# A change to a kernel

A Trainium2 kernel in raw Bass. Each change is traced through the code before it is run; then its result is given, and at the end why.

## The inputs

From the reference program:

~~~python
kernel_name = 'mk_adj_seq_d2_adj_r2_1f9991'
~~~

The reference program's inputs, by name, type and shape:

~~~text
x: float32 [16, 512, 256]
adj: int32 [16, 512, 512]
L0_gnn_Wq: float32 [2, 128, 256]
L0_gnn_bq: float32 [2, 128]
L0_gnn_Wk: float32 [2, 128, 256]
L0_gnn_bk: float32 [2, 128]
L0_gnn_Wc: float32 [2, 256, 256]
L0_gnn_ln_g: float32 [2, 256]
L0_gnn_ln_b: float32 [2, 256]
L1_gnn_Wq: float32 [256, 256]
L1_gnn_bq: float32 [256]
L1_gnn_Wk: float32 [256, 256]
L1_gnn_bk: float32 [256]
L1_gnn_Wv: float32 [256, 256]
L1_gnn_bv: float32 [256]
L1_gnn_Wo: float32 [256, 256]
L1_gnn_bo: float32 [256]
L1_gnn_gamma: float32 [256]
L1_gnn_beta: float32 [256]
~~~

## The kernel

This version passes the check below. Parts that the changes do not touch are left out, as marked.

~~~python
from contextlib import ExitStack
import concourse.bass as bass
from concourse import mybir
P = 128
NB, N, D = 16, 512, 256
F = 128
H, HD = 8, 32
NT = N // P
DC = D // P
LN_EPS = 1e-5
L0_SCALE = float(F) ** -0.5
L1_SCALE = float(HD) ** -0.5
MASKED = -1e30
ALL_MASKED = 1e28
BIG = 3e38
LOOP_SLOTS = [("H", 2, "i"), ("L", 1, "i+1"), ("H", 3, "i"), ("H", 4, "i"), ("H", 5, "i"), ("L", 0, "i+2"),
              ("H", 6, "i"), ("H", 7, "i"), ("H", 0, "i+1"), ("H", 1, "i+1")]
LOOPS = NB - 2
TAIL_SLOTS = ([("H", 2, "i"), ("L", 1, "i+1")] + [("H", h, "i") for h in range(3, 8)]
              + [("H", h, "i+1") for h in range(8)])
AHEAD = 3
LOOP_JOBS = [
    ("V", 1, "i", 0, (0, 1)), ("X", 0, "i+2", 0, (2, 2)), ("QK", 1, "i+2", 0, (4, 5)),
    ("AV", 0, "i+1", 1, (6, 7, 8, 9)), ("R", None, "i", 0, (11,)), ("OG", 1, "i", 0, (11, 13, 14)),
    ("N", None, "i+1", 1, (11,)), ("X2", 0, "i+1", 0, (14, 14)),
    ("XW", 0, "i+2", 0, (16, 17)), ("QH", 0, "i+1", 0, (19, 20)),
    ("AV", 1, "i+2", 0, (22, 23, 24, 25)), ("N", None, "i+2", 0, (27,)), ("QH", 0, "i+1", 1, (27, 28)),
    ("R", None, "i", 1, (31,)), ("OG", 0, "i", 1, (31, 33, 34)),
    ("X", 1, "i+2", 1, (30, 30)), ("QK", 1, "i+2", 1, (32, 33)), ("XW", 1, "i+2", 1, (35, 36)),
    ("WO", 0, "i", 0, (37, 38)),
]
PRO_BLOCKS = [
    ([("L", 0, 0)], [("X", 0, 0, 0), ("QK", 1, 0, 0)],
     [("XW", 0, 0, 0, (0, 0)), ("W", 1, 0, 0, (1,)), ("AV", 0, 0, 0, (2, 3, 3, 3)), ("N", None, 0, 0, (3,))]),
    ([("L", 1, 0)], [("X", 1, 0, 1), ("QK", 0, 0, 1)],
     [("XW", 1, 0, 1, (0, 0)), ("X", 0, 1, 0, (1, 1)), ("QK", 1, 1, 0, (2, 2)),
      ("AV", 0, 0, 1, (2, 3, 3, 3)), ("XW", 1, 1, 0, (3, 3)), ("N", None, 0, 1, (3,))]),
    ([("L", 0, 1)], [],
     [("X2", 0, 0, 0, (0, 0)), ("QH", 1, 0, 0, (1, 1)), ("QH", 0, 0, 1, (2, 2)),
      ("AV", 1, 1, 0, (2, 3, 3, 3)), ("N", None, 1, 0, (3,))]),
    ([("H", 0, 0), ("H", 1, 0)], [],
     [("X", 0, 1, 1, (0, 0)), ("QK", 0, 1, 1, (2, 3)), ("XW", 1, 1, 1, (4, 5))]),
]
TAIL_JOBS = [
    ("V", 1, "i", 0, (0, 1)),
    ("AV", 0, "i+1", 1, (6, 7, 8, 9)), ("R", None, "i", 0, (11,)), ("OG", 1, "i", 0, (11, 13, 14)),
    ("N", None, "i+1", 1, (11,)), ("X2", 0, "i+1", 0, (13, 13)),
    ("QH", 0, "i+1", 0, (15, 16)), ("QH", 0, "i+1", 1, (18, 19)),
    ("R", None, "i", 1, (27,)), ("OG", 1, "i", 1, (27, 29, 30)),
    ("V", 0, "i+1", 0, (31, 32)), ("WO", 1, "i", 0, (33, 34)),
    ("R", None, "i+1", 0, (43,)), ("OG", 0, "i+1", 0, (43, 45, 46)),
    ("R", None, "i+1", 1, (58,)), ("OG", 0, "i+1", 1, (59, 59, 59)), ("WO", 1, "i+1", 0, (59, 59)),
]
PARTS = {"AV": 4, "OG": 3, "R": 1, "N": 1, "W": 1}
DVE_TILES, LAST_DVE_TILES = (3,), (1, 3)
def graph_attention(nc, x, adj, l0, l1, out):
    fp32, fp16, bf16, i32 = mybir.dt.float32, mybir.dt.float16, mybir.dt.bfloat16, mybir.dt.int32
    fp32r = mybir.dt.float32r
    ALU, ACT = mybir.AluOpType, mybir.ActivationFunctionType
    x_v = x.rearrange("b (t p) d -> b p t d", p=P)
    adj_v = adj.rearrange("b (t p) k -> b p t k", p=P)
    out_v = out.rearrange("b (t p) d -> b p t d", p=P)
    ctx = ExitStack()
    with ctx:
        def sb(name, shape, dt=fp32):
            return ctx.enter_context(nc.sbuf_tensor(name, shape, dt))
        def sem(name):
            return ctx.enter_context(nc.semaphore(name))
# ... lines 69 to 71 left out
        wq1 = sb("wq1", [P, 2, DC, D], fp32r)
        wk1 = sb("wk1", [P, 2, DC, D], fp32r)
        wv1 = sb("wv1", [P, 2, DC, D], fp32r)
        wo1 = sb("wo1", [P, DC, D])
        bq0 = sb("bq0", [P, 2])
        bk0 = sb("bk0", [P, 2])
        bq1 = sb("bq1", [P, DC])
        bk1 = sb("bk1", [P, DC])
        gain_c = sb("gain_c", [P, 2, DC])
        shift_c = sb("shift_c", [P, 2, DC])
        bx1 = sb("bx1", [P, D])
        bv1 = sb("bv1", [P, D])
        bo1 = sb("bo1", [P, D])
        gain = sb("gain", [P, 3, D])
        shift = sb("shift", [P, 3, D])
# ... lines 87 to 109 left out
        y_f = sb("y_f", [P, NT, D])
# ... lines 111 to 123 left out
        minus_mean = {s: sb(f"minus_mean_{s}", [P, NT]) for s in "LF"}
        var_eps = {s: sb(f"var_eps_{s}", [P, NT]) for s in "LF"}
        rstd = {s: sb(f"rstd_{s}", [P, NT]) for s in "LF"}
        raw_flat = pt_h[:].rearrange("p h t n -> p (h t n)")
        raw, at = {}, 0
# ... lines 129 to 132 left out
        ps_s = [ctx.enter_context(nc.psum_tensor(f"ps_s{n}", [P, N], fp32)) for n in range(2)]
        ps_t = [ctx.enter_context(nc.psum_tensor(f"ps_t{n}", [P, NT, P], fp32)) for n in range(2)]
        ps_j = [[ctx.enter_context(nc.psum_tensor(f"ps_j{a}{h}", [P, N], fp32)) for h in range(2)]
                for a in range(2)]
        bounce = nc.dram_tensor("bounce", [DC, 4, HD, 4, N], fp16).ap()
        weights_in = sem("weights_in")
        ident_zero, ident_in, half_in = sem("ident_zero"), sem("ident_in"), sem("half_in")
        x_in, adj_in = sem("x_in"), sem("adj_in")
        mask0_ready, mask1_ready = sem("mask0_ready"), sem("mask1_ready")
        maskh_ready = [sem(f"maskh{r}_ready") for r in range(NT)]
        scores_done, masked, exps = sem("scores_done"), sem("masked"), sem("exps")
        transposed, copied_act, copied_dve = sem("transposed"), sem("copied_act"), sem("copied_dve")
        done = {j: sem(f"{j}_done") for j in
                ("X", "QK", "AV", "XW", "X2", "Q", "K", "V", "O", "RB", "WO")}
        xt_hi, qk_hi, xt2_hi = sem("xt_hi"), sem("qk_hi"), sem("xt2_hi")
        xt_ready, qk_ready, xw_ready = sem("xt_ready"), sem("qk_ready"), sem("xw_ready")
        xt2_ready, v_ready = sem("xt2_ready"), sem("v_ready")
        weights0_in, wide_ready = sem("weights0_in"), sem("wide_ready")
        bias_sums, bias_ready = sem("bias_sums"), sem("bias_ready")
        scaled, weights_hi, weights_ready = sem("scaled"), sem("weights_hi"), sem("weights_ready")
        hi_ready = {j: sem(f"{j}_hi_ready") for j in "QK"}
        lo_ready = {j: sem(f"{j}_lo_ready") for j in "QK"}
        bounced = [sem(f"bounced{c}") for c in range(DC)]
        stacked = [sem(f"stacked{c}") for c in range(DC)]
        rinv_ready, r_l_ready = sem("rinv_ready"), sem("r_l_ready")
        sum_f_ready, r_h_ready, r_wide_ready = sem("sum_f_ready"), sem("r_h_ready"), sem("r_wide_ready")
        rb_ready, ot_ready = sem("rb_ready"), sem("ot_ready")
        y_ready = {s: sem(f"y_ready_{s}") for s in "LF"}
        stats_ready = {s: sem(f"stats_ready_{s}") for s in "LF"}
        aggregated = {s: sem(f"aggregated_{s}") for s in "LF"}
        moments_ready = {s: sem(f"moments_ready_{s}") for s in "LF"}
        rstd_ready = {s: sem(f"rstd_ready_{s}") for s in "LF"}
        normed = {s: sem(f"normed_{s}") for s in "LF"}
        gained = {s: sem(f"gained_{s}") for s in "LF"}
        ln_done = {s: sem(f"ln_done_{s}") for s in "LF"}
        xres_ready, out_stored = sem("xres_ready"), sem("out_stored")
        waits_passed = sem("waits_passed")
        FIRST = 2
        N_WEIGHTS0_IN = 3 + 2
        N_WEIGHTS_IN = 4 + 4 + 2 + 2 * 3
        def slots_before(i):
            return sum(len(slots) for slots, _, _ in PRO_BLOCKS) + len(LOOP_SLOTS) * i
        LAST_SLOTS = slots_before(LOOPS) + len(TAIL_SLOTS) - H
        def by_dve(q, r):
            return r in (LAST_DVE_TILES if isinstance(q, int) and q >= LAST_SLOTS else DVE_TILES)
        def copied(q, r):
            mine = [t for t in range(NT) if by_dve(q, t) == by_dve(q, r)]
            before = q * (len(DVE_TILES) if by_dve(q, r) else NT - len(DVE_TILES))
            if isinstance(q, int) and q >= LAST_SLOTS:
                more = (q - LAST_SLOTS) * (len(LAST_DVE_TILES) - len(DVE_TILES))
                before += more if by_dve(q, r) else -more
            return copied_dve if by_dve(q, r) else copied_act, before + mine.index(r) + 1
        def early(count, n):
            return isinstance(count, int) and count < n
        def settle(eng):
            eng.sem_inc(waits_passed, 1)
        def program(walk, loop):
            q, last = 0, []
            for n, (slots, pre, jobs) in enumerate(PRO_BLOCKS):
                after = ("H", 2, 0) if n == len(PRO_BLOCKS) - 1 else None
                walk(block(q, slots, pre=pre, jobs=jobs, last=last, after=after))
                q += len(slots)
                last += [row[:4] for row in (*pre, *jobs)]
            def named(rows, i):
                graph_of = {"i": i, "i+1": i + 1, "i+2": i + 2}
                return [tuple(graph_of.get(v, v) if isinstance(v, str) else v for v in row) for row in rows]
            def before_loop_body(i):
                return [("WO", 0, i - 1, 0), ("XW", 1, i + 1, 1)]
            with loop(0, LOOPS) as i:
                walk(block(slots_before(i), named(LOOP_SLOTS, i), jobs=named(LOOP_JOBS, i),
                           last=before_loop_body(i), before=True, after=("H", 2, i + 1)))
            i = LOOPS
            walk(block(slots_before(i), named(TAIL_SLOTS, i), jobs=named(TAIL_JOBS, i),
                       last=before_loop_body(i), before=True))
        class block:
            def __init__(self, q0, slots, pre=(), jobs=(), last=(), before=False, after=None):
                self.q0, self.slots, self.before, self.after = q0, slots, before, after
                self.n = len(slots) * NT
# ... lines 211 to 220 left out
            def tile(self, k):
                s, r = k // NT, k % NT
                if s < len(self.slots):
                    return (self.q0 + s, r, *self.slots[s])
                return None if self.after is None else (self.q0 + s, r, *self.after)
            def tiles_at(self, k, ahead):
                first = not self.before and k == 0
                ks = range(0 if first else k + ahead, k + ahead + 1)
                return [t for t in map(self.tile, ks) if t is not None]
            def slot_of(self, kind, n, b):
                for s, (kind_, n_, b_) in enumerate(self.slots):
                    same_graph = b is b_ or (isinstance(b, int) and isinstance(b_, int) and b == b_)
                    if (kind_, n_) == (kind, n) and same_graph:
                        return self.q0 + s
                return self.q0 - 1
            def late_jobs(self, k):
                got = list(self.jobs.get(k - 1, ()))
                return got + (list(self.jobs.get(k, ())) if k >= self.n - 1 else [])
        PART_PAIRS = ((0, 0), (0, 1), (1, 0))
        split_weights = [
            [(raw["wq0"][:, l * DC * F:(l + 1) * DC * F], lambda a, l=l: wq0[:, a, l].rearrange("p c f -> p (c f)")),
             (raw["wk0"][:, l * DC * F:(l + 1) * DC * F], lambda a, l=l: wk0[:, a, l].rearrange("p c f -> p (c f)")),
             (raw["wc0"][:, l * DC * D:(l + 1) * DC * D], lambda a, l=l: wc0[:, a, l].rearrange("p c f -> p (c f)"))]
            for l in range(2)]
        split_weights[1] += [
            (raw["wq1"], lambda a: wq1[:, a].rearrange("p c f -> p (c f)")),
            (raw["wk1"], lambda a: wk1[:, a].rearrange("p c f -> p (c f)")),
            (raw["wv1"], lambda a: wv1[:, a].rearrange("p c f -> p (c f)")),
        ]
        blk = ctx.enter_context(nc.Block())
        @blk.sync
        def _(sp):
            sp.dma_start(x0[:], x_v[0]).then_inc(x_in, 16)
            for name, src in (("wq0", l0["Wq"]), ("wk0", l0["Wk"]), ("wc0", l0["Wc"])):
                sp.dma_start(raw[name].rearrange("p (l c f) -> p l c f", l=2, c=DC),
                             src.rearrange("l (c p) f -> p l c f", p=P)).then_inc(weights0_in, 16)
            for dst, src in ((bq0, l0["bq"]), (bk0, l0["bk"])):
                sp.dma_start(dst[:], src).then_inc(weights0_in, 16)
            sp.dma_start(adj_t[:], adj_v[0]).then_inc(adj_in, 16)
            for dst, src in ((raw["wq1"], l1["Wq"]), (raw["wk1"], l1["Wk"]), (raw["wv1"], l1["Wv"]),
                             (wo1[:].rearrange("p c e -> p (c e)"), l1["Wo"])):
                sp.dma_start(dst.rearrange("p (c e) -> p c e", c=DC),
                             src.rearrange("(c p) e -> p c e", p=P)).then_inc(weights_in, 16)
            for dst, src in ((bq1[:], l1["bq"]), (bk1[:], l1["bk"]),
                             (gain_c[:].rearrange("p l c -> p (l c)"), l0["g_c"]),
                             (shift_c[:].rearrange("p l c -> p (l c)"), l0["b_c"])):
                sp.dma_start(dst, src).then_inc(weights_in, 16)
            for dst, src in ((bv1, l1["bv"]), (bo1, l1["bo"])):
                sp.dma_start(dst[:], src.partition_broadcast(P)).then_inc(weights_in, 16)
            for n, (g, s) in enumerate(((l0["g"][0], l0["b"][0]), (l0["g"][1], l0["b"][1]), (l1["g"], l1["b"]))):
                sp.dma_start(gain[:, n], g.partition_broadcast(P)).then_inc(weights_in, 16)
                sp.dma_start(shift[:, n], s.partition_broadcast(P)).then_inc(weights_in, 16)
            def load_adj(b):
                sp.wait_ge(mask0_ready, b)
                settle(sp)
                sp.dma_start(adj_t[:], adj_v[b]).then_inc(adj_in, 16)
            def load_x(b):
                sp.wait_ge(y_ready["L"], 2 * (2 * (b - 1) + 1))
                settle(sp)
                sp.dma_start(x0[:], x_v[b]).then_inc(x_in, 16)
            def copy_mask1(b):
                if not early(b, 1):
                    for r in range(NT):
                        sp.wait_ge(maskh_ready[r], 16 * b)
                        settle(sp)
                sp.wait_ge(mask0_ready, b + 1)
                settle(sp)
                sp.dma_start(mask_a1[:], mask_a0[:]).then_inc(mask1_ready, 16)
            def copy_maskh(b, tiles, each):
                for r in range(NT):
                    sp.wait_ge(masked, tiles + each * (r + 1))
                    settle(sp)
                    sp.wait_ge(mask1_ready, 16 * (b + 1))
                    settle(sp)
                    sp.dma_start(mask_h[:, r], mask_a1[:, r]).then_inc(maskh_ready[r], 16)
            def stack_parts(c, b, tiles):
                for j in "QK":
                    sp.wait_ge(hi_ready[j], DC * b + c + 1)
                    settle(sp)
                    sp.wait_ge(lo_ready[j], DC * b + c + 1)
                    settle(sp)
                sp.dma_start(bounce[c].rearrange("g d a n -> (g d) a n"), parts[:, c]).then_inc(bounced[c], 16)
                sp.wait_ge(bounced[c], 16 * (b + 1))
                settle(sp)
                if not early(tiles, 1):
                    sp.wait_ge(scores_done, tiles)
                    settle(sp)
                for s in range(4):
                    qa, ka = s // 2, 2 + s % 2
                    for dst, a in ((0, qa), (1, ka)):
                        sp.dma_start(stack[HD * s:HD * s + HD, 4 * c:4 * c + 4, dst, :],
                                     bounce[c, :, :, a, :].rearrange("g d n -> d g n")).then_inc(stacked[c], 16)
# ... lines 313 to 322 left out
                load_adj(i + 2)
                stack_parts(0, i + 1, (q0 + 3) * NT)
                copy_maskh(i + 1, (q0 + 7) * NT, 1)
                copy_mask1(i + 2)
                stack_parts(1, i + 1, (q0 + 8) * NT)
            q0 = slots_before(LOOPS)
            stack_parts(0, LOOPS + 1, (q0 + 3) * NT)
            copy_maskh(LOOPS + 1, (q0 + 6) * NT, 1)
            stack_parts(1, LOOPS + 1, (q0 + 7) * NT)
        @blk.gpsimd
        def _(pool):
            pool.memset(ident[:], 1.0).then_inc(ident_zero, 1)
            pool.memset(minus_half[:], -0.5).then_inc(half_in, 1)
            pool.wait_ge(ident_zero, 1)
            pool.affine_select(out=ident[:], in_=ident[:], compare_op=ALU.is_equal, fill=0.0, base=0,
                               pattern=[[-1, P]], channel_multiplier=1).then_inc(ident_in, 1)
            def make_mask(b, tiles):
                pool.wait_ge(adj_in, 16 * (b + 1))
                pool.wait_ge(masked, tiles)
                pool.wait_ge(mask1_ready, 16 * b)
                settle(pool)
                pool.tensor_scalar(mask_a0[:], adj_t[:], 0.0, MASKED, ALU.is_equal, ALU.mult)\
                    .then_inc(mask0_ready, 1)
            def rstd_of(s, c):
                pool.wait_ge(moments_ready[s], c + 1)
                pool.tensor_tensor(rstd[s][:], var_eps[s][:], minus_half[:], ALU.pow).then_inc(rstd_ready[s], 1)
            def gain_and_shift(s, c, y, norm, dst):
                g = gain[:, norm:norm + 1, :].to_broadcast([P, NT, D])
                h = shift[:, norm:norm + 1, :].to_broadcast([P, NT, D])
                pool.tensor_tensor(dst[:], y[:], g, ALU.mult).then_inc(gained[s], 1)
                pool.wait_ge(gained[s], c + 1)
                pool.tensor_tensor(dst[:], dst[:], h, ALU.add).then_inc(ln_done[s], 1)
            def layer_norm_l0(b, l, dst):
                rstd_of("L", 2 * b + l)
                pool.wait_ge(normed["L"], 2 * b + l + 1)
                gain_and_shift("L", 2 * b + l, y_l, l, dst)
            def residual(b):
                pool.wait_ge(ln_done["L"], 2 * b + 2)
                pool.tensor_tensor(y_f[:], x2[:], bo1[:].unsqueeze(1).to_broadcast([P, NT, D]), ALU.add)\
                    .then_inc(xres_ready, 1)
            def finish(b):
                rstd_of("F", b)
                pool.wait_ge(rstd_ready["F"], b + 1)
                settle(pool)
                for t in range(NT):
                    last = pool.tensor_scalar(y_f[:, t], y_f[:, t], minus_mean["F"][:, t:t + 1],
                                              rstd["F"][:, t:t + 1], ALU.add, ALU.mult)
                last.then_inc(normed["F"], 1)
                pool.wait_ge(normed["F"], b + 1)
                gain_and_shift("F", b, y_f, 2, y_f)
                pool.wait_ge(ln_done["F"], b + 1)
                pool.dma_start(out_v[b], y_f[:]).then_inc(out_stored, 16)
                pool.wait_ge(out_stored, 16 * (b + 1))
            pool.wait_ge(weights_in, 16 * N_WEIGHTS_IN)
            layer_norm_l0(0, 0, x1)
            layer_norm_l0(0, 1, x2)
            layer_norm_l0(1, 0, x1)
            with pool.Fori(0, LOOPS) as i:
                residual(i)
                make_mask(i + 2, (slots_before(i) - 2) * NT)
                layer_norm_l0(i + 1, 1, x2)
                layer_norm_l0(i + 2, 0, x1)
                finish(i)
            residual(NB - 2)
            layer_norm_l0(NB - 1, 1, x2)
            finish(NB - 2)
            residual(NB - 1)
            finish(NB - 1)
        @blk.tensor
        def _(pe):
            def bank(pair, half, before):
                name, b, l = before or (None, None, None)
                if name == "W":
                    pe.wait_ge(bias_ready, 1)
                if name == "X":
                    pe.wait_ge(xt_ready, 2 * (2 * b + l) + half + 1)
                if name == "QK":
                    pe.wait_ge(qk_ready, 2 * (2 * b + l) + half + 1)
                if name == "XW":
                    pe.wait_ge(xw_ready, 2 * (2 * b + l) + half + 1)
                if name == "AV":
                    pe.wait_ge(y_ready["L"], 2 * (2 * b + l) + half + 1)
                if name == "X2":
                    pe.wait_ge(xt2_ready, 2 * b + half + 1)
                if name == "QH":
                    pe.wait_ge(lo_ready["QK"[half]], DC * b + l + 1)
                if name == "V":
                    pe.wait_ge(v_ready, 2 * b + half + 1)
                if name == "OG":
                    pe.wait_ge(rb_ready if half else ot_ready, FIRST + 2 * b + l + 1)
                if name == "WO":
                    pe.wait_ge(y_ready["F"], FIRST + 2 * b + half + 1)
                return ps_j[pair][half]
            def scores(q, r, kind, n, b):
# ... lines 417 to 426 left out
                else:
                    if r == 0 and n % 4 == 0:
                        pe.wait_ge(stacked[n // 4], 16 * 8 * (b + 1))
                    pe.matmul(ps_s[r % 2][:], stack[:, n, 0, r * P:(r + 1) * P], stack[:, n, 1, :],
                              start=True, stop=True).then_inc(scores_done, 1)
            def split_product(dst, lhs, rhs):
                terms = [(a, c, e) for e in range(DC) for a, c in PART_PAIRS]
                for n, (a, c, e) in enumerate(terms):
                    last = pe.matmul(dst, lhs(a, e), rhs(c, e), start=n == 0, stop=n == len(terms) - 1)
                return last
            def transposes(q, r, kind, n, b):
                pe.wait_ge(exps, NT * q + r + 1)
                if not early(NT * q + r, 2):
                    pe.wait_ge(*(copied(q, r - 2) if r >= 2 else copied(q - 1, r + 2)))
                for t in range(NT):
                    last = pe.transpose(ps_t[r % 2][:, t], probs[:, r, t * P:(t + 1) * P], ident[:])
                last.then_inc(transposed, 1)
            def job(name, pair, b, l, half, before, blk_):
                L = 2 * b + l
                if name == "W":
                    def shift_through(n, w, c0, shift_n):
                        for c in range(DC):
                            last = pe.matmul(ps_j[pair][1][:, n:n + 1], w(c)[:, c0:c0 + P],
                                             shift_c[:, shift_n, c:c + 1], start=c == 0, stop=c == DC - 1)
                        return last
                    bank(pair, 0, before)
                    bank(pair, 1, before)
                    pe.wait_ge(weights_in, 16 * N_WEIGHTS_IN)
                    pe.wait_ge(wide_ready, 1)
                    for n, w in enumerate((raw["wc0"][:, DC * D:], raw["wv1"])):
                        for c in range(DC):
                            pe.matmul(ps_j[pair][0][:, n * D:(n + 1) * D], shift_wide[:, n, c],
                                      w[:, c * D:(c + 1) * D], start=c == 0, stop=c == DC - 1)
                    for n, raw_n in enumerate(("wq0", "wk0")):
                        shift_through(n, lambda c: raw[raw_n][:, (DC + c) * F:(DC + c + 1) * F], 0, 0)
                    for n, raw_n in enumerate(("wq1", "wk1")):
                        for g in range(DC):
                            last = shift_through(2 + 2 * n + g, lambda c: raw[raw_n][:, c * D:(c + 1) * D], g * P, 1)
                    last.then_inc(bias_sums, 1)
                if name == "X":
                    if l == 0:
                        pe.wait_ge(x_in, 16 * (b + 1))
                    else:
                        pe.wait_ge(normed["L"], 2 * b + 1)
                    src = y_l if l else x0
                    out_bank = bank(pair, half, before)
                    for t in range(NT):
                        last = pe.transpose(out_bank[:, t * P:(t + 1) * P], src[:, t, half * P:(half + 1) * P], ident[:])
                    last.then_inc(done["X"], 1)
                if name == "X2":
                    pe.wait_ge(normed["L"], 2 * b + 2)
                    out_bank = bank(pair, half, before)
                    for t in range(NT):
                        last = pe.transpose(out_bank[:, t * P:(t + 1) * P], y_l[:, t, half * P:(half + 1) * P], ident[:])
                    last.then_inc(done["X2"], 1)
                if name == "QK":
                    pe.wait_ge(xt_ready, 2 * L + 2)
                    if early(L, 2) and half == 0:
                        pe.wait_ge(weights_ready, L + 1)
                    out_bank = bank(pair, half, before)
                    w = (wq0, wk0)[half]
                    last = split_product(out_bank[:], lambda a, c: w[:, a, l, c], lambda a, c: xt[:, a, c])
                    last.then_inc(done["QK"], 1)
                if name == "AV":
                    r = half
# ... lines 492 to 495 left out
                    for t in range(NT):
                        last = pe.matmul(out_bank[:, (r % 2) * D:(r % 2 + 1) * D], pt_l[:, t, r * P:(r + 1) * P],
                                         xw[:, l, t], start=t == 0, stop=t == NT - 1)
                    last.then_inc(done["AV"], 1)
                if name == "XW":
                    pe.wait_ge(xt_ready, 2 * L + 2)
                    out_bank = bank(pair, half, before)
                    for t in range(2):
                        at = (2 * half + t) * P
                        last = split_product(out_bank[:, t * D:(t + 1) * D],
                                             lambda a, c: xt[:, a, c, at:at + P], lambda a, c: wc0[:, a, l, c])
                    last.then_inc(done["XW"], 1)
                if name == "QH":
                    pe.wait_ge(xt2_ready, 2 * b + 2)
                    out_bank = bank(pair, half, before)
                    w = (wq1, wk1)[half]
                    last = split_product(out_bank[:], lambda a, c: w[:, a, c, l * P:(l + 1) * P],
                                         lambda a, c: xt2[:, a, c])
                    last.then_inc(done["QK"[half]], 1)
                if name == "V":
                    pe.wait_ge(xt2_ready, 2 * b + 2)
# ... lines 517 to 553 left out
            def walk(b_):
                for j in b_.pre:
                    job(*j, b_)
                for k in range(b_.n):
# ... lines 558 to 562 left out
                    transposes(*b_.tile(k))
# ... lines 564 to 571 left out
        def _(act):
            def exp(q, r, kind, n, b):
                tile = NT * q + r
                act.wait_ge(masked, tile + 1)
                if not early(tile, 4):
                    act.wait_ge(transposed, tile - 3)
                nm, total = (nm_l, sum_l) if kind == "L" else (nm_h, sum_h)
                act.activation(probs[:, r], masked_s[:, r], ACT.Exp, bias=nm[:, n, r:r + 1], scale=-1.0,
                               accum_out=total[:, n, r:r + 1]).then_inc(exps, 1)
            def copy_tile(q, r, kind, n, b):
                act.wait_ge(transposed, NT * q + r + 1)
                dst = (pt_l if kind == "L" else pt_h[:, n % 4])[:, :, r * P:(r + 1) * P]
                act.activation(dst, ps_t[r % 2][:], ACT.Copy).then_inc(copied_act, 1)
            def job(name, pair, b, l, half, before, blk_):
                L = 2 * b + l
                if pair is None:
                    return
                bank = ps_j[pair][half % 2][:]
                if name == "W":
                    act.wait_ge(scaled, 1)
                    for full, part in split_weights[1]:
                        act.activation(part(0), full, ACT.Copy).then_inc(weights_hi, 1)
                if name == "X":
                    act.wait_ge(done["X"], 2 * L + half + 1)
                    act.activation(xt[:, 0, half], bank, ACT.Copy).then_inc(xt_hi, 1)
                if name == "X2":
                    act.wait_ge(done["X2"], 2 * b + half + 1)
                    act.activation(xt2[:, 0, half], bank, ACT.Copy).then_inc(xt2_hi, 1)
                if name == "QK":
                    act.wait_ge(done["QK"], 2 * L + half + 1)
                    dst, bias = ((qt0, bq0), (kt0, bk0))[half]
                    act.activation(dst[:, 0], bank, ACT.Identity, bias=bias[:, l:l + 1]).then_inc(qk_hi, 1)
                if name == "XW" and l == 0:
                    act.wait_ge(done["XW"], 2 * L + half + 1)
                    act.activation(xw[:, 0, 2 * half:2 * half + 2].rearrange("p t e -> p (t e)"), bank, ACT.Copy)\
                        .then_inc(xw_ready, 1)
                if name == "QH":
                    act.wait_ge(done["QK"[half]], DC * b + l + 1)
                    if not early(b, 1):
                        act.wait_ge(bounced[l], 16 * b)
                    bias = (bq1, bk1)[half]
                    act.activation(parts[:, l, 2 * half], bank, ACT.Identity, bias=bias[:, l:l + 1])\
                        .then_inc(hi_ready["QK"[half]], 1)
                if name == "OG" and half == 2:
                    g = l
                    act.wait_ge(done["RB"], FIRST + 2 * b + g + 1)
                    act.wait_ge(ot_ready, FIRST + 2 * b + g)
                    act.activation(rb[:], ps_j[pair][1][:], ACT.Copy).then_inc(rb_ready, 1)
            def walk(b_):
                for j in b_.pre:
                    job(*j, b_)
                for k in range(b_.n):
                    for t in b_.tiles_at(k, 1):
                        exp(*t)
                    copy_now(b_, k)
                    for j in b_.late_jobs(k):
                        job(*j, b_)
            def copy_now(b_, k):
                t = b_.tile(k)
                if not by_dve(*t[:2]):
                    copy_tile(*t)
            act.sem_inc(rb_ready, FIRST)
            act.wait_ge(weights0_in, 16 * N_WEIGHTS0_IN)
            for full, part in split_weights[0]:
                act.activation(part(0), full, ACT.Copy).then_inc(weights_hi, 1)
            program(walk, act.Fori)
        @blk.vector
        def _(dve):
            def mask(q, r, kind, n, b):
                tile = NT * q + r
                dve.wait_ge(scores_done, tile + 1)
                if not early(tile, 4):
                    dve.wait_ge(exps, tile - 3)
                if kind == "L":
# ... lines 646 to 656 left out
            def copy_tile(q, r, kind, n, b):
                dve.wait_ge(transposed, NT * q + r + 1)
                dst = (pt_l if kind == "L" else pt_h[:, n % 4])[:, :, r * P:(r + 1) * P]
                dve.tensor_copy(dst, ps_t[r % 2][:]).then_inc(copied_dve, 1)
            def statistics(s, c, y, half):
                dve.wait_ge(y_ready[s], (FIRST if s == "F" else 0) + 2 * c + half + 1)
# ... lines 663 to 665 left out
                if half == 1:
# ... lines 667 to 673 left out
                    dve.tensor_scalar(var_eps[s][:], moments[s][:, :, 1], LN_EPS, None, ALU.add)\
                        .then_inc(moments_ready[s], 1)
            def low_part(dst, full, high, ready):
                dve.tensor_tensor(dst, full, high, ALU.subtract).then_inc(ready, 1)
            def low_weights(n):
                for m, (full, part) in enumerate(split_weights[n]):
                    dve.wait_ge(weights_hi, n * len(split_weights[0]) + m + 1)
                    last = dve.tensor_tensor(part(1), full, part(0).bitcast(fp32), ALU.subtract)
                last.then_inc(weights_ready, 1)
            def make_mask(b):
                dve.wait_ge(adj_in, 16 * (b + 1))
                if b:
                    dve.wait_ge(mask1_ready, 16 * b)
                dve.tensor_scalar(mask_a0[:], adj_t[:], 0.0, MASKED, ALU.is_equal, ALU.mult)\
                    .then_inc(mask0_ready, 1)
            def job(name, pair, b, l, half, before, blk_):
                L = 2 * b + l
                if name == "W":
                    dve.wait_ge(weights_in, 16 * N_WEIGHTS_IN)
                    dve.tensor_copy(shift_wide[:], shift_c[:].unsqueeze(3).to_broadcast([P, 2, DC, P]))\
                        .then_inc(wide_ready, 1)
                    dve.wait_ge(bias_sums, 1)
                    sums, wide_sums = ps_j[pair][1], ps_j[pair][0]
                    dve.tensor_tensor(bq0[:, 1:2], bq0[:, 1:2], sums[:, 0:1], ALU.add)
                    dve.tensor_tensor(bk0[:, 1:2], bk0[:, 1:2], sums[:, 1:2], ALU.add)
                    dve.tensor_tensor(bq1[:], bq1[:], sums[:, 2:4], ALU.add)
                    dve.tensor_tensor(bk1[:], bk1[:], sums[:, 4:6], ALU.add)
                    dve.tensor_copy(bx1[:], wide_sums[:, 0:D])
                    dve.tensor_tensor(bv1[:], bv1[:], wide_sums[:, D:2 * D], ALU.add).then_inc(bias_ready, 1)
                    for c in range(DC):
                        for raw_n, width in (("wq0", F), ("wk0", F), ("wc0", D)):
                            w = raw[raw_n][:, (DC + c) * width:(DC + c + 1) * width]
                            dve.tensor_scalar(w, w, gain_c[:, 0, c:c + 1], None, ALU.mult)
                        for raw_n in ("wq1", "wk1", "wv1"):
                            w = raw[raw_n][:, c * D:(c + 1) * D]
                            last = dve.tensor_scalar(w, w, gain_c[:, 1, c:c + 1], None, ALU.mult)
                    last.then_inc(scaled, 1)
                    low_weights(1)
                    return
                if name == "N":
                    dve.wait_ge(rstd_ready["L"], L + 1)
                    for t in range(NT):
                        last = dve.tensor_scalar(y_l[:, t], y_l[:, t], minus_mean["L"][:, t:t + 1],
                                                 rstd["L"][:, t:t + 1], ALU.add, ALU.mult)
                    last.then_inc(normed["L"], 1)
                    return
                if name == "R":
                    g = l
                    G = 2 * b + g
                    dve.wait_ge(exps, NT * (blk_.slot_of("H", 4 * g + 3, b) + 1))
                    heads = slice(4 * g, 4 * g + 4)
                    dve.scalar_tensor_tensor(sum_f[:], nm_h[:, heads], ALL_MASKED, sum_h[:, heads],
                                             ALU.is_lt, ALU.mult).then_inc(sum_f_ready, 1)
                    dve.wait_ge(sum_f_ready, G + 1)
                    dve.reciprocal(r_h[:], sum_f[:]).then_inc(r_h_ready, 1)
# ... lines 729 to 743 left out
                if name == "QK":
                    dve.wait_ge(qk_hi, 2 * L + half + 1)
                    dst, bias = ((qt0, bq0), (kt0, bk0))[half]
                    dve.scalar_tensor_tensor(dst[:, 1], bank, bias[:, l:l + 1], dst[:, 0].bitcast(fp32),
                                             ALU.add, ALU.subtract).then_inc(qk_ready, 1)
                if name == "XW" and l == 1:
                    dve.wait_ge(done["XW"], 2 * L + half + 1)
                    dve.tensor_tensor(xw[:, 1, nts], two, bx1[:].unsqueeze(1).to_broadcast([P, 2, D]), ALU.add)\
                        .then_inc(xw_ready, 1)
                if name == "AV" and half % 2 == 1:
                    if half == 1:
                        dve.wait_ge(done["AV"], NT * L + 2)
                        dve.reciprocal(rinv_l[:], sum_l[:, l]).then_inc(rinv_ready, 1)
                        dve.wait_ge(rinv_ready, L + 1)
                        dve.scalar_tensor_tensor(r_l[:], nm_l[:, l], ALL_MASKED, rinv_l[:], ALU.is_lt,
                                                 ALU.mult).then_inc(r_l_ready, 1)
                        dve.wait_ge(r_l_ready, L + 1)
                        if not early(L, 1):
# ... lines 762 to 764 left out
                        else:
                            dve.wait_ge(ln_done["L"], 2 * b + 1)
                    dve.wait_ge(done["AV"], NT * L + half + 1)
                    src = x1 if l else x0
                    for t in range(2):
# ... lines 770 to 785 left out
                if name == "OG" and half == 2:
                    g = l
                    dve.wait_ge(done["O"], 2 * (2 * b + g + 1))
                    dve.wait_ge(rb_ready, FIRST + 2 * b + g + 1)
                    dve.tensor_tensor(ot[:, g], ps_j[pair][0][:], rb[:], ALU.mult).then_inc(ot_ready, 1)
                if name == "WO":
                    dve.wait_ge(done["WO"], 2 * b + half + 1)
                    dve.wait_ge(xres_ready, b + 1)
                    dve.tensor_tensor(y_f[:, nts], two, y_f[:, nts], ALU.add).then_inc(y_ready["F"], 1)
                    statistics("F", b, y_f, half)
            def walk(b_):
# ... lines 797 to 800 left out
                for k in range(b_.n):
                    for t in b_.tiles_at(k, 2):
                        mask(*t)
                    t = b_.tile(k)
                    if by_dve(*t[:2]):
                        copy_tile(*t)
                    for j in b_.late_jobs(k):
                        job(*j, b_)
            dve.sem_inc(y_ready["F"], FIRST)
            dve.sem_inc(ot_ready, FIRST)
            dve.wait_ge(weights0_in, 16 * N_WEIGHTS0_IN)
            low_weights(0)
            make_mask(0)
            program(walk, dve.Fori)
def kernel(**inputs):
    import numpy as _np
    import concourse.bacc as _bacc
    from concourse import mybir as _mybir
    from concourse.bass_utils import run_bass_kernel_spmd as _run
    nc = _bacc.Bacc("TRN2", target_bir_lowering=False, num_devices=1)
    arrays = {}
    def dram(name, a):
        a = _np.ascontiguousarray(a)
        arrays[name] = a
        return nc.dram_tensor(name, a.shape, _mybir.dt.from_np(a.dtype), kind="ExternalInput").ap()
    def arr(name):
        return _np.asarray(inputs[name])
    x = dram("x_dram", arr("x"))
    adj = dram("adj_dram", arr("adj"))
    l0 = {
        "Wq": dram("l0_wq", arr("L0_gnn_Wq").transpose(0, 2, 1)),
        "Wk": dram("l0_wk", arr("L0_gnn_Wk").transpose(0, 2, 1)),
        "Wc": dram("l0_wc", arr("L0_gnn_Wc").transpose(0, 2, 1)),
        "bq": dram("l0_bq", arr("L0_gnn_bq").T),
        "bk": dram("l0_bk", arr("L0_gnn_bk").T),
        "g": dram("l0_g", arr("L0_gnn_ln_g")),
        "g_c": dram("l0_g_columns", arr("L0_gnn_ln_g").reshape(2 * DC, P).T),
        "b_c": dram("l0_b_columns", arr("L0_gnn_ln_b").reshape(2 * DC, P).T),
        "b": dram("l0_b", arr("L0_gnn_ln_b")),
    }
    l1 = {
        "Wq": dram("l1_wq", arr("L1_gnn_Wq")),
        "Wk": dram("l1_wk", arr("L1_gnn_Wk")),
        "Wv": dram("l1_wv", arr("L1_gnn_Wv")),
        "Wo": dram("l1_wo", arr("L1_gnn_Wo")),
        "bq": dram("l1_bq", arr("L1_gnn_bq").reshape(2, 128).T),
        "bk": dram("l1_bk", arr("L1_gnn_bk").reshape(2, 128).T),
        "bv": dram("l1_bv", arr("L1_gnn_bv")),
        "bo": dram("l1_bo", arr("L1_gnn_bo")),
        "g": dram("l1_g", arr("L1_gnn_gamma")),
        "b": dram("l1_b", arr("L1_gnn_beta")),
    }
    out = nc.dram_tensor("out_dram", arrays["x_dram"].shape, _mybir.dt.float32, kind="ExternalOutput").ap()
    graph_attention(nc, x, adj, l0, l1, out)
    r = _run(nc, [arrays], core_ids=[0])
    return r.results[0]["out_dram"]
~~~

## The check

Each version is built for the chip and then run in the instruction-level simulator with its race detector on. The run must end, and the outputs must be finite and agree with the reference within bounds. A version can fail by a data race, a semaphore race, a deadlock, NaN or inf, wrong values, a read of memory that it has not written, or a refusal by the build. The simulator fills memory that was never written with NaN and refuses most reads of bytes that still belong to an earlier tile. The race detector takes semaphore waits and drains, with what follows from them, as order. Queue order serves between TensorE's matmuls and transposes, except in the row-tile case below; on another engine it does not order a compute instruction's write after an earlier compute instruction's read, whatever the distance. It also counts as data races, when nothing orders them, two engines on one PSUM bank and 32-partition quadrant, reads included; two matmuls from different row tiles of one tiling mode into one bank and quadrant; and two Pool instructions in which different Q7 cores both read or both write the same 16 partitions, the cores being counted from each operand's start partition. A wait on an engine's compute instruction covers its earlier compute instructions. Most reads of SBUF or PSUM bytes last written under another tensor's name are refused, padding included.

## Change 1, to the kernel above

~~~diff
--- before.py
+++ after.py
@@ -30,16 +30,16 @@
     ("WO", 0, "i", 0, (37, 38)),
 ]
 PRO_BLOCKS = [
-    ([("L", 0, 0)], [("X", 0, 0, 0), ("QK", 1, 0, 0)],
-     [("XW", 0, 0, 0, (0, 0)), ("W", 1, 0, 0, (1,)), ("AV", 0, 0, 0, (2, 3, 3, 3)), ("N", None, 0, 0, (3,))]),
+    ([("L", 0, 0)], [("X", 0, 0, 0), ("S", 1, 0, 0), ("QK", 0, 0, 0)],
+     [("XW", 1, 0, 0, (0, 0)), ("W", None, 0, 0, (1,)), ("AV", 0, 0, 0, (2, 3, 3, 3)), ("N", None, 0, 0, (3,))]),
     ([("L", 1, 0)], [("X", 1, 0, 1), ("QK", 0, 0, 1)],
-     [("XW", 1, 0, 1, (0, 0)), ("X", 0, 1, 0, (1, 1)), ("QK", 1, 1, 0, (2, 2)),
-      ("AV", 0, 0, 1, (2, 3, 3, 3)), ("XW", 1, 1, 0, (3, 3)), ("N", None, 0, 1, (3,))]),
+     [("XW", 1, 0, 1, (0, 0)), ("AV", 0, 0, 1, (2, 3, 3, 3)), ("X", 1, 1, 0, (3, 3)), ("N", None, 0, 1, (3,)),
+      ("X2", 0, 0, 0, (3, 3)), ("QK", 1, 1, 0, (3, 3)), ("QH", 0, 0, 0, (3, 3)), ("XW", 1, 1, 0, (3, 3)),
+      ("QH", 0, 0, 1, (3, 3))]),
     ([("L", 0, 1)], [],
-     [("X2", 0, 0, 0, (0, 0)), ("QH", 1, 0, 0, (1, 1)), ("QH", 0, 0, 1, (2, 2)),
-      ("AV", 1, 1, 0, (2, 3, 3, 3)), ("N", None, 1, 0, (3,))]),
+     [("AV", 1, 1, 0, (2, 3, 3, 3)), ("N", None, 1, 0, (3,))]),
     ([("H", 0, 0), ("H", 1, 0)], [],
-     [("X", 0, 1, 1, (0, 0)), ("QK", 0, 1, 1, (2, 3)), ("XW", 1, 1, 1, (4, 5))]),
+     [("X", 1, 1, 1, (0, 0)), ("QK", 0, 1, 1, (2, 3)), ("XW", 1, 1, 1, (4, 5))]),
 ]
 TAIL_JOBS = [
     ("V", 1, "i", 0, (0, 1)),
@@ -51,7 +51,7 @@
     ("R", None, "i+1", 0, (43,)), ("OG", 0, "i+1", 0, (43, 45, 46)),
     ("R", None, "i+1", 1, (58,)), ("OG", 0, "i+1", 1, (59, 59, 59)), ("WO", 1, "i+1", 0, (59, 59)),
 ]
-PARTS = {"AV": 4, "OG": 3, "R": 1, "N": 1, "W": 1}
+PARTS = {"AV": 4, "OG": 3, "R": 1, "N": 1, "S": 1, "W": 1}
 DVE_TILES, LAST_DVE_TILES = (3,), (1, 3)
 def graph_attention(nc, x, adj, l0, l1, out):
     fp32, fp16, bf16, i32 = mybir.dt.float32, mybir.dt.float16, mybir.dt.bfloat16, mybir.dt.int32
@@ -147,7 +147,7 @@
         xt_hi, qk_hi, xt2_hi = sem("xt_hi"), sem("qk_hi"), sem("xt2_hi")
         xt_ready, qk_ready, xw_ready = sem("xt_ready"), sem("qk_ready"), sem("xw_ready")
         xt2_ready, v_ready = sem("xt2_ready"), sem("v_ready")
-        weights0_in, wide_ready = sem("weights0_in"), sem("wide_ready")
+        weights0_in, biases_in, wide_ready = sem("weights0_in"), sem("biases_in"), sem("wide_ready")
         bias_sums, bias_ready = sem("bias_sums"), sem("bias_ready")
         scaled, weights_hi, weights_ready = sem("scaled"), sem("weights_hi"), sem("weights_ready")
         hi_ready = {j: sem(f"{j}_hi_ready") for j in "QK"}
@@ -166,10 +166,12 @@
         gained = {s: sem(f"gained_{s}") for s in "LF"}
         ln_done = {s: sem(f"ln_done_{s}") for s in "LF"}
         xres_ready, out_stored = sem("xres_ready"), sem("out_stored")
+        last_rows, last_stored = sem("last_rows"), sem("last_stored")
         waits_passed = sem("waits_passed")
         FIRST = 2
-        N_WEIGHTS0_IN = 3 + 2
-        N_WEIGHTS_IN = 4 + 4 + 2 + 2 * 3
+        N_WEIGHTS0_IN = 2 + 3 + 3
+        N_BIASES_IN = 5
+        N_WEIGHTS_IN = 2 + 2 * 3
         def slots_before(i):
             return sum(len(slots) for slots, _, _ in PRO_BLOCKS) + len(LOOP_SLOTS) * i
         LAST_SLOTS = slots_before(LOOPS) + len(TAIL_SLOTS) - H
@@ -251,22 +253,21 @@
         @blk.sync
         def _(sp):
             sp.dma_start(x0[:], x_v[0]).then_inc(x_in, 16)
+            for dst, src in ((gain_c[:].rearrange("p l c -> p (l c)"), l0["g_c"]),
+                             (shift_c[:].rearrange("p l c -> p (l c)"), l0["b_c"])):
+                sp.dma_start(dst, src).then_inc(weights0_in, 16)
             for name, src in (("wq0", l0["Wq"]), ("wk0", l0["Wk"]), ("wc0", l0["Wc"])):
                 sp.dma_start(raw[name].rearrange("p (l c f) -> p l c f", l=2, c=DC),
                              src.rearrange("l (c p) f -> p l c f", p=P)).then_inc(weights0_in, 16)
-            for dst, src in ((bq0, l0["bq"]), (bk0, l0["bk"])):
-                sp.dma_start(dst[:], src).then_inc(weights0_in, 16)
+            for name, src in (("wq1", l1["Wq"]), ("wk1", l1["Wk"]), ("wv1", l1["Wv"])):
+                sp.dma_start(raw[name].rearrange("p (c e) -> p c e", c=DC),
+                             src.rearrange("(c p) e -> p c e", p=P)).then_inc(weights0_in, 16)
+            for dst, src in ((bq0, l0["bq"]), (bk0, l0["bk"]), (bq1, l1["bq"]), (bk1, l1["bk"])):
+                sp.dma_start(dst[:], src).then_inc(biases_in, 16)
             sp.dma_start(adj_t[:], adj_v[0]).then_inc(adj_in, 16)
-            for dst, src in ((raw["wq1"], l1["Wq"]), (raw["wk1"], l1["Wk"]), (raw["wv1"], l1["Wv"]),
-                             (wo1[:].rearrange("p c e -> p (c e)"), l1["Wo"])):
-                sp.dma_start(dst.rearrange("p (c e) -> p c e", c=DC),
-                             src.rearrange("(c p) e -> p c e", p=P)).then_inc(weights_in, 16)
-            for dst, src in ((bq1[:], l1["bq"]), (bk1[:], l1["bk"]),
-                             (gain_c[:].rearrange("p l c -> p (l c)"), l0["g_c"]),
-                             (shift_c[:].rearrange("p l c -> p (l c)"), l0["b_c"])):
-                sp.dma_start(dst, src).then_inc(weights_in, 16)
-            for dst, src in ((bv1, l1["bv"]), (bo1, l1["bo"])):
-                sp.dma_start(dst[:], src.partition_broadcast(P)).then_inc(weights_in, 16)
+            sp.dma_start(bv1[:], l1["bv"].partition_broadcast(P)).then_inc(biases_in, 16)
+            sp.dma_start(wo1[:], l1["Wo"].rearrange("(c p) e -> p c e", p=P)).then_inc(weights_in, 16)
+            sp.dma_start(bo1[:], l1["bo"].partition_broadcast(P)).then_inc(weights_in, 16)
             for n, (g, s) in enumerate(((l0["g"][0], l0["b"][0]), (l0["g"][1], l0["b"][1]), (l1["g"], l1["b"]))):
                 sp.dma_start(gain[:, n], g.partition_broadcast(P)).then_inc(weights_in, 16)
                 sp.dma_start(shift[:, n], s.partition_broadcast(P)).then_inc(weights_in, 16)
@@ -329,6 +330,10 @@
             stack_parts(0, LOOPS + 1, (q0 + 3) * NT)
             copy_maskh(LOOPS + 1, (q0 + 6) * NT, 1)
             stack_parts(1, LOOPS + 1, (q0 + 7) * NT)
+            for t in range(NT):
+                sp.wait_ge(last_rows, t + 1)
+                sp.dma_start(out_v[NB - 1][:, t], y_f[:, t]).then_inc(last_stored, 16)
+            sp.wait_ge(last_stored, 16 * NT)
         @blk.gpsimd
         def _(pool):
             pool.memset(ident[:], 1.0).then_inc(ident_zero, 1)
@@ -387,12 +392,12 @@
             layer_norm_l0(NB - 1, 1, x2)
             finish(NB - 2)
             residual(NB - 1)
-            finish(NB - 1)
+            rstd_of("F", NB - 1)
         @blk.tensor
         def _(pe):
             def bank(pair, half, before):
                 name, b, l = before or (None, None, None)
-                if name == "W":
+                if name == "S":
                     pe.wait_ge(bias_ready, 1)
                 if name == "X":
                     pe.wait_ge(xt_ready, 2 * (2 * b + l) + half + 1)
@@ -443,7 +448,7 @@
                 last.then_inc(transposed, 1)
             def job(name, pair, b, l, half, before, blk_):
                 L = 2 * b + l
-                if name == "W":
+                if name == "S":
                     def shift_through(n, w, c0, shift_n):
                         for c in range(DC):
                             last = pe.matmul(ps_j[pair][1][:, n:n + 1], w(c)[:, c0:c0 + P],
@@ -451,7 +456,7 @@
                         return last
                     bank(pair, 0, before)
                     bank(pair, 1, before)
-                    pe.wait_ge(weights_in, 16 * N_WEIGHTS_IN)
+                    pe.wait_ge(weights0_in, 16 * N_WEIGHTS0_IN)
                     pe.wait_ge(wide_ready, 1)
                     for n, w in enumerate((raw["wc0"][:, DC * D:], raw["wv1"])):
                         for c in range(DC):
@@ -474,6 +479,8 @@
                         last = pe.transpose(out_bank[:, t * P:(t + 1) * P], src[:, t, half * P:(half + 1) * P], ident[:])
                     last.then_inc(done["X"], 1)
                 if name == "X2":
+                    if early(b, 1) and half == 0:
+                        pe.wait_ge(weights_in, 16 * N_WEIGHTS_IN)
                     pe.wait_ge(normed["L"], 2 * b + 2)
                     out_bank = bank(pair, half, before)
                     for t in range(NT):
@@ -584,13 +591,18 @@
                 act.activation(dst, ps_t[r % 2][:], ACT.Copy).then_inc(copied_act, 1)
             def job(name, pair, b, l, half, before, blk_):
                 L = 2 * b + l
-                if pair is None:
-                    return
-                bank = ps_j[pair][half % 2][:]
+                if name == "S":
+                    act.wait_ge(weights0_in, 16 * N_WEIGHTS0_IN)
+                    for full, part in split_weights[0]:
+                        act.activation(part(0), full, ACT.Copy).then_inc(weights_hi, 1)
+                    act.wait_ge(biases_in, 16 * N_BIASES_IN)
                 if name == "W":
                     act.wait_ge(scaled, 1)
                     for full, part in split_weights[1]:
                         act.activation(part(0), full, ACT.Copy).then_inc(weights_hi, 1)
+                if pair is None:
+                    return
+                bank = ps_j[pair][half % 2][:]
                 if name == "X":
                     act.wait_ge(done["X"], 2 * L + half + 1)
                     act.activation(xt[:, 0, half], bank, ACT.Copy).then_inc(xt_hi, 1)
@@ -631,9 +643,6 @@
                 if not by_dve(*t[:2]):
                     copy_tile(*t)
             act.sem_inc(rb_ready, FIRST)
-            act.wait_ge(weights0_in, 16 * N_WEIGHTS0_IN)
-            for full, part in split_weights[0]:
-                act.activation(part(0), full, ACT.Copy).then_inc(weights_hi, 1)
             program(walk, act.Fori)
         @blk.vector
         def _(dve):
@@ -688,10 +697,12 @@
                     .then_inc(mask0_ready, 1)
             def job(name, pair, b, l, half, before, blk_):
                 L = 2 * b + l
-                if name == "W":
-                    dve.wait_ge(weights_in, 16 * N_WEIGHTS_IN)
+                if name == "S":
+                    dve.wait_ge(weights0_in, 16 * N_WEIGHTS0_IN)
                     dve.tensor_copy(shift_wide[:], shift_c[:].unsqueeze(3).to_broadcast([P, 2, DC, P]))\
                         .then_inc(wide_ready, 1)
+                    low_weights(0)
+                    dve.wait_ge(biases_in, 16 * N_BIASES_IN)
                     dve.wait_ge(bias_sums, 1)
                     sums, wide_sums = ps_j[pair][1], ps_j[pair][0]
                     dve.tensor_tensor(bq0[:, 1:2], bq0[:, 1:2], sums[:, 0:1], ALU.add)
@@ -700,6 +711,8 @@
                     dve.tensor_tensor(bk1[:], bk1[:], sums[:, 4:6], ALU.add)
                     dve.tensor_copy(bx1[:], wide_sums[:, 0:D])
                     dve.tensor_tensor(bv1[:], bv1[:], wide_sums[:, D:2 * D], ALU.add).then_inc(bias_ready, 1)
+                    make_mask(0)
+                if name == "W":
                     for c in range(DC):
                         for raw_n, width in (("wq0", F), ("wk0", F), ("wc0", D)):
                             w = raw[raw_n][:, (DC + c) * width:(DC + c + 1) * width]
@@ -709,6 +722,7 @@
                             last = dve.tensor_scalar(w, w, gain_c[:, 1, c:c + 1], None, ALU.mult)
                     last.then_inc(scaled, 1)
                     low_weights(1)
+                if name in "SW":
                     return
                 if name == "N":
                     dve.wait_ge(rstd_ready["L"], L + 1)
@@ -808,10 +822,17 @@
                         job(*j, b_)
             dve.sem_inc(y_ready["F"], FIRST)
             dve.sem_inc(ot_ready, FIRST)
-            dve.wait_ge(weights0_in, 16 * N_WEIGHTS0_IN)
-            low_weights(0)
-            make_mask(0)
             program(walk, dve.Fori)
+            dve.wait_ge(weights_in, 16 * N_WEIGHTS_IN)
+            dve.wait_ge(moments_ready["F"], NB)
+            for t in range(NT):
+                dve.scalar_tensor_tensor(y_f[:, t], y_f[:, t], minus_mean["F"][:, t:t + 1], gain[:, 2],
+                                         ALU.add, ALU.mult).then_inc(normed["F"], 1)
+            dve.wait_ge(rstd_ready["F"], NB)
+            for t in range(NT):
+                dve.wait_ge(normed["F"], NB - 1 + t + 1)
+                dve.scalar_tensor_tensor(y_f[:, t], y_f[:, t], rstd["F"][:, t:t + 1], shift[:, 2],
+                                         ALU.mult, ALU.add).then_inc(last_rows, 1)
 def kernel(**inputs):
     import numpy as _np
     import concourse.bacc as _bacc
~~~

### Trace

1. Hunks in order.
   - PRO_BLOCKS: new row "S" on pair 1 in block 0's pre. QK b=0 l=0 moves to pair 0 and XW to pair 1. "W" has pair None. X2, QH 0, QK and XW of graph 1 gather in block 1 at k=3. Block 2 keeps AV and N. Block 3's X moves to pair 1.
   - PARTS gains S.
   - Semaphores biases_in, last_rows and last_stored are new, and the load counts change.
   - SP: loads are reordered, and four row stores are added at the end.
   - Pool: `finish(NB - 1)` becomes `rstd_of("F", NB - 1)`.
   - PE: "W" work becomes "S"; X2 gets a weights_in wait.
   - ACT: split_weights[0] moves into S, and the pair None return moves down.
   - DVE: S and W are split; a final norm of y_f comes after `program`.

2. Do the load counts match?
   - weights0_in: gain_c and shift_c (2), wq0/wk0/wc0 (3), wq1/wk1/wv1 (3) give 8, and the constant is 2+3+3.
   - biases_in: bq0, bk0, bq1, bk1, bv1 give 5.
   - weights_in: wo1, bo1 and six gain/shift give 8, and the constant is 2+6.
   - Every wait is for the full total. The Trainium skill's DMA page says an intermediate value does not tell which bytes landed; none is used. The counts are right.

3. Who covers each loaded tensor now?
   - bo1, gain, shift on Pool: `pool.wait_ge(weights_in, ...)` remains at its start.
   - wo1 on PE: X2 with b=0, half 0 waits weights_in, before any WO.
   - gain_c, shift_c and raw: DVE, ACT and PE each wait weights0_in in S.
   - bq0 and its kin: ACT and DVE wait biases_in in S, before QK. gain[:, 2] and shift[:, 2] on DVE: weights_in is waited after `program`.
   - No reader is left without a wait among the printed lines.

4. Can block 0's pre deadlock?
   - PE: X, then S (weights0_in, wide_ready), increments bias_sums, then QK (xt_ready 2, weights_ready 1).
   - ACT: X, then three copies taking weights_hi to 3, then biases_in, then QK.
   - DVE: X low parts, wide_ready, low_weights(0) waiting weights_hi 1..3 and giving weights_ready 1, then bias_sums, bias_ready, make_mask(0), QK.
   - wide_ready precedes the bias_sums wait, and PE needs nothing later from DVE. No cycle.

5. Does the in-place scaling in W race with readers of raw?
   - PE's reads of raw in S end at bias_sums, which DVE waits for before W.
   - ACT's split_weights[0] and low_weights(0) read columns [0, DC*width), while W writes from DC*width on. The wq1, wk1 and wv1 raws are read by PE only until `scaled`.
   - ACT then waits scaled 1 and raises weights_hi to 4..9; low_weights(1) waits 3+m+1. This also orders DVE's own read after its write. weights_ready becomes 2, which QK L=1 awaits in block 1.
   - raw lies in pt_h, first overwritten by H tile copies in block 3. Those follow transposed, exps and masked of H tiles, and DVE issues those masks after low_weights(1). Closed.

6. bq0: ACT reads column 0 for L=0 while DVE wrote column 1, so the bytes are disjoint. For L=1 the weights_ready 2 wait at PE and done["QK"] order ACT's read. bx1 is read only after done["XW"], and PE had passed bias_ready. bq1 and bk1 follow the same chain.

7. PSUM banks, pair by pair, by the `before` names. How `before` is built is left out; `last` holds rows without a half, which points to one entry per pair.
   - Pair 0: X(0,0), QK(0,0) waits xt_ready half+1, AV(0,0) waits qk_ready, QK(0,1) waits y_ready, AV(0,1) waits qk_ready, X2 waits y_ready 2+half+1, QH l=0 waits xt2_ready, QH l=1 waits lo_ready 1, block 3's QK waits lo_ready 2.
   - Pair 1: S, XW(0,0) waits bias_ready, X(0,1) waits xw_ready, XW(0,1) waits xt_ready, X(1,0) waits xw_ready 2+half+1, QK(1,0) waits xt_ready 4+half+1, XW(1,0) waits qk_ready, AV(1,0) waits xw_ready, X(1,1) waits y_ready 4+half+1, XW(1,1) waits xt_ready.
   - `bank` tests "S" where it tested "W", and no PE path remains for W. At loop entry pair 0 last held QK and pair 1 last XW, as the old rows had it; the first trip's WO wait is FIRST-2+half+1 = half+1, met by the seed. What protects pair 0 there is the scores of ("L",1,1): they need qk_ready, and at AHEAD 3 they are issued at k=1, before X at k=2. All the bank reuse is ordered.

8. Buffers touched by moved jobs.
   - xt: X(1,0) is overwritten by ACT after done["X"], which PE issues after QK(0,1) and XW(0,1).
   - qt0/kt0: QK(1,0) at k=3 comes after all four scores of block 1, since `first` covers tiles 0..3 at k=0 with AHEAD 3.
   - y_l: X2 reads it in block 1 after normed 2; AV(1,0) writes it only after a later done["AV"]. Pool's read is covered by the ln_done waits, some of which are left out.
   - xw[:, 0]: XW(1,0) follows AV(0,0). xt2 and parts take their first writes.

9. Block 1 order at k=3: could PE's X2 wait for a DVE N that waits on something behind X2? N needs rstd_ready 2 from Pool, from DVE statistics in AV half 3, and PE issues AV first. X(1,0) needs x_in 32; load_x(1) waits y_ready 2, reached in block 0. Some SP prologue lines are left out, but X came earlier in block 1 before. The events that SP could await either stay or move earlier. Open only on unseen lines, with nothing pointing to a cycle.

10. ACT's S has pair 1 and falls through with no other name matching; W is handled above the None return. DVE's `name in "SW"` holds only for S and W, since "XW" is not a substring. Nothing stray runs.

11. The ending. Pool: finish(14) raises normed["F"] to 15, waits out_stored, then residual(15), and rstd_of waits moments_ready 16, giving rstd_ready 16.
   - DVE waits moments_ready 16. Its incrementing instruction writes var_eps last in `statistics`, so that wait also covers the statistics reads of y_f before the in-place write.
   - First pass: t=0..3 raises normed to 16..19. Can it meet Pool's wait for 15? Those increments follow xres_ready 16, which follows finish(14), so no.
   - Second pass waits 16+t, i.e. NB-1+t+1, and rstd_ready 16: read after write ordered. (y - mean)*gain*rstd + shift is the same norm. Operands are [P, 256] SBUF with [P, 1] scalars, legal.

12. SP stores: wait last_rows t+1, then rows t of y_f to out_v[15][:, t]; both are [P, 256]. Pool no longer stores graph 15, so there is no double write. `settle` is absent before these DMAs, unlike the other SP ones that stand behind a wait; each wait stands directly before its DMA, as Pool's store in `finish` does. last_stored reaches 64 = 16*NT. Three semaphores are added, out of the 256 on the core, of which some are reserved.

13. Weighing: no fault is found. The riskiest new access is DVE's in-place rewrite of y_f beside its own earlier reads and Pool's use; `dve.wait_ge(moments_ready["F"], NB)` and the xres_ready chain close it. Residual doubt lies in the omitted SP prologue and `__init__`. The forecast is a pass.

Verdict before the run: it passes the check (chance of passing: 86 in 100).

### Result

The version passed the check.

## Why change 1 passed

A near version failed with a data race:

~~~text
RaceCondition: Single-core race (core 0)
READ(minus_mean_F) without proper synchronization with prior op WRITE(minus_mean_F) which is DVE instruction #2725, but this READ is only synchronized with DVE instructions through #2724.
Prior Instruction I-5003 : DVE TensorScalarPtr wait:S[aggregated_F]>=16 out=[dt.float32@minus_mean_F_set:[[4, 128], [1, 4]]] in=[dt.float32@moments_F_set:[[8, 128], [2, 4]], -1] op0=AluOpType.mult reverse0=False op1=AluOpType.bypass reverse1=False apply_transpose=False is_tensor_scalar_addr=False is_scalar_tensor_tensor=False is_tensor_tensor_scan=False negate_second_output=False 
[cut]
~~~

From that version to this one:

~~~diff
--- before.py
+++ after.py
@@ -166,5 +166,6 @@
         gained = {s: sem(f"gained_{s}") for s in "LF"}
         ln_done = {s: sem(f"ln_done_{s}") for s in "LF"}
-        xres_ready, last_rows, out_stored = sem("xres_ready"), sem("last_rows"), sem("out_stored")
+        xres_ready, out_stored = sem("xres_ready"), sem("out_stored")
+        last_rows, last_stored = sem("last_rows"), sem("last_stored")
         waits_passed = sem("waits_passed")
         FIRST = 2
@@ -332,6 +333,6 @@
             for t in range(NT):
                 sp.wait_ge(last_rows, t + 1)
-                sp.dma_start(out_v[NB - 1][:, t], y_f[:, t]).then_inc(out_stored, 16)
-            sp.wait_ge(out_stored, 16 * (NB - 1 + NT))
+                sp.dma_start(out_v[NB - 1][:, t], y_f[:, t]).then_inc(last_stored, 16)
+            sp.wait_ge(last_stored, 16 * NT)
         @blk.gpsimd
         def _(pool):
@@ -823,4 +824,6 @@
             dve.sem_inc(ot_ready, FIRST)
             program(walk, dve.Fori)
+            dve.wait_ge(weights_in, 16 * N_WEIGHTS_IN)
+            dve.wait_ge(moments_ready["F"], NB)
             for t in range(NT):
                 dve.scalar_tensor_tensor(y_f[:, t], y_f[:, t], minus_mean["F"][:, t:t + 1], gain[:, 2],
~~~

The weakest place is the new end on DVE. Its first `scalar_tensor_tensor` takes `minus_mean["F"][:, t:t + 1]` as a scalar operand, which DVE itself wrote a few instructions before in `statistics`. Queue order does not make that read safe: the Trainium skill's VectorE page says the drain does not protect a same-engine read after write, and measured a stale [P, 1] scalar operand between two consecutive instructions with no semaphore. There one intervening instruction removed the effect, and here the `var_eps` instruction intervenes, so the failure shown is the race detector's, which takes waits and drains as order.

The line that keeps it right is `dve.wait_ge(moments_ready["F"], NB)`. The increment to 16 is carried by the `var_eps` instruction of graph 15. By the check's rule, a wait on an engine's compute instruction covers its earlier compute instructions, so the `minus_mean` write is covered.

The near version lacked this wait. Its message names the write, DVE #2725, waiting `aggregated_F` >= 16 (the last graph), and says the read was synchronized only through #2724. The message as shown does not print the reader, but among the printed lines only the first `scalar_tensor_tensor` loop reads `minus_mean` of the last graph. The added `moments_ready` wait lies directly before that loop; the other differing lines, the `weights_in` wait and `last_stored`, do not order `minus_mean`.

In the kernel before the change, Pool read `minus_mean` in `finish`, behind `rstd_of`, which waits `moments_ready`.

The trace in hindsight. The forecast was right. Step 11 decided it: it quoted the `moments_ready` wait of 16 and step 13 named it as the closing line. But it credited the wait with the statistics reads of `y_f` and never mentioned the fresh `minus_mean` operand, which the near version shows to be the exposed access. Recounted: loads 8, 5 and 8; `weights_hi` 4 to 9; `normed` 16 to 19; `last_stored` 64. One reason in step 9 is false: it says that the events SP could await stay or move earlier, but `make_mask(0)` moved from before `program` into S, behind the `bias_sums` wait, so the first `mask0_ready`, which `load_adj` and `copy_mask1` await, comes later in DVE's order. Its conclusion still holds, since the loads that S waits for are issued by SP without any wait before them. Steps 7, 8 and 9 rested partly on left-out lines: how `before` is built, the layer-0 scores, the SP prologue. The pass settles those doubts, and the missing `settle` before the new SP stores, for the simulator only; the chip was not run.

To carry over. When a final step moves from one engine onto the engine that produced its [P, 1] statistics, check that a semaphore wait covers the last write of each scalar operand; the wait used by the old consumer does not come along by itself.
